# A change to a kernel

A Trainium2 kernel in Tile for eight cores. Each change is traced through the code before it is run; then its result is given, and at the end why.

## The inputs

From the reference program:

~~~python
kernel_name = 'mk_seq_preln_d2_jaxref_r8_228978'
~~~

The reference program's inputs, by name, type and shape, before any split over the cores:

~~~text
L0_attn_x: bfloat16 [8, 512, 128]
L0_attn_Wq: bfloat16 [128, 128]
L0_attn_Wk: bfloat16 [128, 128]
L0_attn_Wv: bfloat16 [128, 128]
L0_attn_Wbeta: bfloat16 [128, 4]
L0_attn_Wo: bfloat16 [128, 128]
L0_attn_g_norm: bfloat16 [32]
L0_ffn_ln1_g: bfloat16 [128]
L0_ffn_ln1_b: bfloat16 [128]
L0_ffn_ln2_g: bfloat16 [128]
L0_ffn_ln2_b: bfloat16 [128]
L0_ffn_wq: bfloat16 [128, 128]
L0_ffn_bq: bfloat16 [128]
L0_ffn_wk: bfloat16 [128, 128]
L0_ffn_bk: bfloat16 [128]
L0_ffn_wv: bfloat16 [128, 128]
L0_ffn_bv: bfloat16 [128]
L0_ffn_wo: bfloat16 [128, 128]
L0_ffn_bo: bfloat16 [128]
L0_ffn_gate_w: bfloat16 [128, 8]
L0_ffn_gate_b: bfloat16 [8]
L0_ffn_w1: bfloat16 [8, 128, 512]
L0_ffn_b1: bfloat16 [8, 512]
L0_ffn_w2: bfloat16 [8, 512, 128]
L0_ffn_b2: bfloat16 [8, 128]
L1_attn_w_qkv: bfloat16 [128, 3072]
L1_attn_w_out: bfloat16 [1024, 128]
L1_attn_b_out: bfloat16 [128]
L1_attn_ln_gamma: bfloat16 [128]
L1_attn_ln_beta: bfloat16 [128]
L1_ffn_w_freq_real: bfloat16 [128, 128]
L1_ffn_w_freq_imag: bfloat16 [128, 128]
L1_ffn_bias: bfloat16 [128]
~~~

## The kernel

This version passes the check below. Parts that the changes do not touch are left out, as marked.

~~~python
import math
import numpy as np
import ml_dtypes
import concourse.tile as tile
import concourse.bass as bass
from concourse import mybir
from concourse.kernels.custom_comms.mesh import tile_mesh_allgather_device
BF = mybir.dt.bfloat16
F32 = mybir.dt.float32
AF = mybir.ActivationFunctionType
OP = mybir.AluOpType
AX = mybir.AxisListType
# ... lines 13 to 20 left out
def _consts():
# ... lines 22 to 46 left out
    addf("cos", np.cos(ang))
    addf("sin", np.sin(ang))
    addf("mask16", i[:, None] // 8 == np.arange(16)[None])
    addf("mask4", i[:, None] // 32 == np.arange(4)[None])
    slot = np.where(i < 8, i, np.where((i >= 32) & (i < 40), i - 32, -1))
    addf("slot", np.broadcast_to(slot[None], (128, 128)))
    same = slot[None, :40] == np.arange(8)[:, None]
# ... lines 54 to 56 left out
def kernel(tc, ins, outs):
    nc = tc.nc
    out = outs[0]
    V, S, G, T, Y = nc.vector, nc.scalar, nc.gpsimd, nc.tensor, nc.sync
# ... lines 61 to 64 left out
    with tc.sbuf_pool(name="w", bufs=1) as wp, tc.sbuf_pool(name="wk", bufs=2) as wk, tc.psum_pool(name="ps", bufs=1) as pp:
# ... lines 66 to 79 left out
        G.memset(identt[:], 1.0)
        G.affine_select(identt[:], identt[:], pattern=[[1, 128]], compare_op=OP.is_equal, fill=0.0, base=0, channel_multiplier=-1)
# ... lines 82 to 84 left out
        CF = lambda n: cfs[:, fcol[n][0]:fcol[n][0] + fcol[n][1]]
        def load(name, shape, src, dt=BF, eng=None):
            t = wp.tile(shape, dt, name=name)
            (eng or Y).dma_start(t[:], src)
# ... lines 89 to 93 left out
        for h in range(4):
            G.dma_start(vt[32 * h:32 * h + 32, 6:7], ins["L0_attn_g_norm"].rearrange("(p o) -> p o", o=1))
        wkk = load("wkk", [128, 128], ins["L0_ffn_wk"][:, :])
        wq = load("wq", [128, 128], ins["L0_ffn_wq"][:, :])
        for i, k in enumerate(vecs):
            G.dma_start(vt[:, i:i + 1], ins[k].rearrange("(p o) -> p o", o=1))
        G.dma_start(cfs[:], cf_d[:, :])
# ... lines 101 to 103 left out
        G.memset(rows[:], 0.0)
        gw = load("gw", [128, 8], ins["L0_ffn_gate_w"][:, :])
        G.tensor_copy(vtf[:, 0:7], vt[:, 0:7])
# ... lines 107 to 109 left out
        G.tensor_scalar_mul(WoG[:], WoA[:], vtf[:, 6:7])
# ... lines 111 to 114 left out
        w2 = load("w2", [128, 8, 4, 128], ins["L0_ffn_w2"].rearrange("e (c p) h -> p e c h", p=128))
        b1r = load("b1r", [32, 128], ins["L0_ffn_b1"].rearrange("e (c f) -> (e c) f", f=128))
        b2r = wp.tile([40, 128], BF, name="b2r")
        G.memset(b2r[:], 0.0)
        for o in (0, 32):
            Y.dma_start(b2r[o:o + 8, :], ins["L0_ffn_b2"][:, :])
        wqkv = load("wqkv", [128, 3072], ins["L1_attn_w_qkv"][:, :])
        wout = load("wout", [128, 8, 128], ins["L1_attn_w_out"].rearrange("(g p) o -> p g o", p=128))
        def rep(name, key):
            t = wp.tile([128, 128], BF, name=name)
            Y.dma_start(t[:], ins[key].rearrange("(o f) -> o f", o=1).to_broadcast([128, 128]))
            return t
        gam, bet = rep("gam", "L1_attn_ln_gamma"), rep("bet", "L1_attn_ln_beta")
        wfr = load("wfr", [128, 128], ins["L1_ffn_w_freq_real"][:, :])
        wfi = load("wfi", [128, 128], ins["L1_ffn_w_freq_imag"][:, :])
        bankno = [0]
        def bank(dt=F32, n=512, tag=None):
            bankno[0] += 1
            return pp.tile([128, n], dt, name="bk", tag=tag or ("m", "pva", "m", "pvb")[bankno[0] % 4], bufs=1 if (tag or ("m", "pva", "m", "pvb")[bankno[0] % 4]) != "m" else 2)
        def pair():
            return pp.tile([128, 2, 512], F32, name="pr", tag="sc", bufs=2)
        def row_attention(n, dh, scale, q_of, k_of, mask, v_of, o_of):
            for h in range(n):
                for q in range(4):
                    qm = wk.tile([128, 128], BF, name="sqm", tag="sqm")
                    V.tensor_scalar(qm[:], q_of(h, q), mask(h), 1.0, OP.mult, OP.mult)
                    ps = bank(tag="pva")
                    T.matmul(ps[:], lhsT=qm[:], rhs=k_of(h), start=True, stop=True)
                    mx = wk.tile([128, 4], F32, name="smx", tag="smx")
                    V.tensor_reduce(mx[:, 0:1], ps[:], axis=AX.X, op=OP.max)
                    V.tensor_scalar_mul(mx[:, 1:2], mx[:, 0:1], -scale)
                    P = wk.tile([128, 2, 4, 128], BF, name="P", tag="P", bufs=4)[:, 0].rearrange("p a b -> p (a b)")
                    S.activation(P, ps[:], AF.Exp, scale=scale, bias=mx[:, 1:2], accum_out=mx[:, 2:3])
                    V.reciprocal(mx[:, 3:4], mx[:, 2:3])
                    pt = bank(BF, tag="m")
                    for kt in range(4):
                        T.transpose(pt[:, kt * 128:(kt + 1) * 128], P[:, kt * 128:(kt + 1) * 128], ident)
                    PT_ = wk.tile([128, 2, 4, 128], BF, name="P", tag="P", bufs=4)[:, 0].rearrange("p a b -> p (a b)")
                    V.tensor_copy(PT_, pt[:])
                    po_ = bank(tag="pvb")
                    for kt in range(4):
                        T.matmul(po_[:, 0:dh], lhsT=PT_[:, kt * 128:(kt + 1) * 128], rhs=v_of(kt, h), start=(kt == 0), stop=(kt == 3))
                    V.tensor_scalar(o_of(h, q), po_[:, 0:dh], mx[:, 3:4], 1.0, OP.mult, OP.mult)
        def flag_reg(cnt, n, name):
            p = bank(tag="m")
            T.matmul(p[0:1, 0:1], lhsT=cnt, rhs=one[0:n, :], start=True, stop=True)
            f = wp.tile([1, 1], mybir.dt.int32, name=name)
            V.tensor_copy(f[:], p[0:1, 0:1])
            return f
        m16 = wp.tile([128, 16], BF, name="m16")
        G.tensor_copy(m16[:], CF("mask16"))
        one = wp.tile([128, 1], BF, name="one")
        G.memset(one[:], 1.0)
        def stats(src, nm):
            st = wk.tile([128, 4, 6], F32, name="st", tag="st")
            mv = wp.tile([128, 4, 2], F32, name="mv" + nm)
            for t in range(4):
                V.bn_stats(st[:, t, :], src[:, t, :])
# ... lines 173 to 177 left out
        def ln(dst, src, eps, scale=1.0):
            S.activation(dst, src, AF.Ln, bias=epsc(eps), scale=scale)
        def mexp(dst):
            S.activation(dst, dst, AF.Exp, scale=-0.5)
        def rsqrt(dst, src, eps, scale=1.0):
            ln(dst, src, eps, scale)
# ... lines 184 to 190 left out
        for t in range(4):
            V.tensor_scalar(xh[:, t, :], x0[:, t, :], mv[:, t, 0:1], rs[:, t:t + 1], OP.subtract, OP.mult)
# ... lines 193 to 197 left out
        for t in range(4):
# ... lines 199 to 201 left out
            S.activation(sq[:, t, :], p[:, 0:256], AF.Square)
            if t % 2 == 1:
                V.tensor_reduce(ss[:, t - 1:t + 1].rearrange("p t h -> p (t h)"), sq[:, t - 1:t + 1].rearrange("p t (h d) -> p (t h) d", d=32), axis=AX.X, op=OP.add)
        rn = wp.tile([128, 4, 8], F32, name="rn")
        S.activation(rn[:], ss[:], AF.Ln)
        S.activation(rn[:], rn[:], AF.Exp, scale=-0.5)
        be = wp.tile([128, 4, 4], F32, name="be")
        for t in range(4):
            S.activation(be[:, t, :], proj[t][:, 384:388], AF.Exp, scale=-1.0)
# ... lines 211 to 216 left out
        for t in range(4):
            V.tensor_tensor(qk[:, t], proj[t][:, 0:256].rearrange("p (h d) -> p h d", d=32), rn[:, t, :].unsqueeze(2).to_broadcast([128, 8, 32]), OP.mult)
            V.tensor_tensor(vb(t), proj[t][:, 256:384].rearrange("p (h d) -> p h d", d=32), be[:, t, :].unsqueeze(2).to_broadcast([128, 4, 32]), OP.mult)
            V.tensor_tensor(kb(t), qk[:, t, 4:8, :], be[:, t, :].unsqueeze(2).to_broadcast([128, 4, 32]), OP.mult)
        qT, kT, kbT = [wp.tile([128, 512], BF, name=n) for n in ("qT", "kT", "kbT")]
        for src, dst, eng in ((lambda t: qk[:, t, 0:4, :], qT, S.copy), (lambda t: qk[:, t, 4:8, :], kT, V.tensor_copy), (kb, kbT, S.copy)):
# ... lines 223 to 225 left out
            eng(dst[:], pT[:])
        Q1 = wp.tile([128, 8, 4, 512], BF, name="Q1")
        Af, PT = [Q1[:, g].rearrange("p h (t j) -> p h t j", t=4) for g in (0, 1)]
        NTf = Q1[:, 2].rearrange("p h (t j) -> p (h t) j", t=4)
        Z0, Zb = [Q1[:, 3, 2 * i:2 * i + 2].rearrange("p h (t j) -> p (h t) j", t=8) for i in range(2)]
        Za = Q1[:, 4, 0:2].rearrange("p h (t j) -> p (h t) j", t=8)
        G.memset(NTf, 0.0)
# ... lines 233 to 237 left out
        def gram_blocks(lh, rh, evac):
            for hp in range(2):
                pr = pair()
                for t in range(4):
                    for hh in range(2):
                        h = 2 * hp + hh
                        for b in range(4):
                            cs = slice(t * 128 + 32 * b, t * 128 + 32 * b + 32)
                            T.matmul(pr[32 * b:32 * b + 32, hh, t * 32:(t + 1) * 32], lhsT=lh[32 * h:32 * h + 32, cs], rhs=rh[32 * h:32 * h + 32, cs], start=True, stop=True, tile_position=(32 * h, 32 * b))
                ac = wk.tile([128, 8, 32], BF, name="ac", tag="ac", bufs=4)
                S.copy(ac[:].rearrange("p (h t) j -> p h (t j)", h=2), pr[:, :, 0:128])
                evac(hp, ac[:])
        def ev_a(f, a):
            V.tensor_tensor(L8[:, f], a, bc8("m8"), OP.mult)
            G.tensor_tensor(L32[:, f], a, bc8("m32"), OP.mult)
            V.tensor_tensor(XX[:, f, 0], a, bc8("m1"), OP.mult)
            V.tensor_tensor(XX[:, f, 0], XX[:, f, 0], bc8("id"), OP.add)
        def ev_at(f, a):
            V.tensor_tensor(XX[:, f, 1], a, bc8("m1t"), OP.mult)
            V.tensor_tensor(XX[:, f, 1], XX[:, f, 1], bc8("id"), OP.add)
        def gram(lh, rh, evac):
            for hp in range(2):
                pr = pair()
                for t in range(4):
                    for hh in range(2):
                        h = 2 * hp + hh
                        sl = slice(32 * h, 32 * h + 32)
                        T.matmul(pr[:, hh, t * 128:(t + 1) * 128], lhsT=lh[sl, t * 128:(t + 1) * 128], rhs=rh[sl, t * 128:(t + 1) * 128], start=True, stop=True)
                evac(hp, pr[:].rearrange("p h (t j) -> p (h t) j", j=128))
# ... lines 267 to 274 left out
        gram(kT, qT, lambda hp, p: S.copy(hv(PT, hp), p))
        for hp in range(2):
            G.tensor_tensor(hv(PT, hp), hv(PT, hp), bcm("causal", 8), OP.mult)
        v32 = lambda p, o: p[:, o * 256:(o + 1) * 256].rearrange("p (q j) -> p q j", j=32)
        for L, last in ((L8, False), (L32, True)):
            NT = wk.tile([128, 2, 8, 32], BF, name="NT", tag="NT")
            for f in range(2):
                p = bank()
                diag(v32(p, 0), L[:, f], XX[:, f, 1])
                S.copy(NT[:, f], v32(p, 0))
            Yc = [XX[:, f, 0] for f in range(2)]
            for it in range(2):
                for f in range(2):
                    p = bank()
                    diag(v32(p, 0), NT[:, f], Yc[f])
                    y = wk.tile([128, 8, 32], BF, name="Yh", tag="Yh", bufs=6)
# ... lines 291 to 294 left out
            else:
                gram(kbT, kT, lambda hp, p: S.copy(hv(Af, hp), p))
# ... lines 297 to 314 left out
        V.tensor_scalar(nbr[:], nb[:], 0.0, -1.0, OP.max, OP.mult)
# ... lines 316 to 318 left out
        pat = lambda n: CF(n).rearrange("p (e j) -> p e j", e=8)
        for c in range(4):
            G.tensor_tensor(RB[:, :, c, :], pat("same"), col(b1T, c), OP.mult)
            G.tensor_tensor(RBo[:], pat("others"), col(nbr, c), OP.mult)
            G.tensor_tensor(RB[:, :, c, :], RB[:, :, c, :], RBo[:], OP.add)
        for f in range(2):
# ... lines 325 to 331 left out
            (V.tensor_copy if f == 0 else S.copy)(Z0[:, 8 * f:8 * f + 8, :], pv8)
        pr = pair()
        p3 = bank()
        for b, pb in ((1, pr[:, 0, :]), (2, pr[:, 1, :]), (3, p3[:])):
# ... lines 336 to 340 left out
            if b == 2:
                S.mul(dst, pn[0:32 * b], -1.0)
# ... lines 343 to 348 left out
        for it in range(3):
            Zn = (Za, Zb, None)[it]
            for f in range(2):
                p = bank()
                if f == 1:
                    T.matmul(p[:], lhsT=ident, rhs=Z0[:, 8:16, :].rearrange("p q j -> p (q j)"), start=True, stop=False, skip_group_check=True)
                for q in range(8):
                    T.matmul(p[:, q * 64:(q + 1) * 64], lhsT=NTf[:, 8 * f + q, :], rhs=Z[:, 8 * f + q, :], start=(f == 0), stop=True, skip_group_check=True)
                pz = p[:].rearrange("p (q j) -> p q j", j=64)
                z0 = Z0[:, 8 * f:8 * f + 8, :]
                if it < 2:
                    if f == 0:
                        V.tensor_tensor(Zn[:, 0:8, :], pz, z0, OP.add)
                    else:
                        S.copy(Zn[:, 8:16, :], pz)
                else:
                    for x, dst in ((1, W), (0, U0)):
# ... lines 366 to 370 left out
                        else:
                            S.copy(d, pp_)
# ... lines 373 to 380 left out
        po2 = [pair(), pair()]
        pS = bank(tag="pva")
        for t in range(4):
# ... lines 384 to 389 left out
            if t < 3:
                T.matmul(pS[:, 0:128], lhsT=qk[:, t, 4:8, :].rearrange("p h d -> p (h d)"), rhs=U[:, t], start=(t == 0), stop=True, skip_group_check=True)
                V.tensor_tensor(Sb[:, t + 1], pS[:, 0:128], C("blk"), OP.mult)
            o = po2[t // 2][:, t % 2, 0:128]
            if t > 0:
                T.matmul(o, lhsT=qT[:, t * 128:(t + 1) * 128], rhs=Sb[:, t], start=True, stop=False, skip_group_check=True)
            for h in range(4):
                T.matmul(o[:, h * 32:h * 32 + 32], lhsT=PT[:, h, t], rhs=U[:, t, h * 32:h * 32 + 32], start=(t == 0 and h == 0), stop=True, skip_group_check=True)
# ... lines 398 to 400 left out
        osq, on, oT = [wp.tile([128, 4, 128], d, name=n) for n, d in (("osq", F32), ("on", BF), ("oT", BF))]
# ... lines 402 to 404 left out
        def chunk(t):
            o = po2[t // 2][:, t % 2, 0:128]
            d = {}
            def a0():
                S.activation(osq[:, t], o, AF.Square)
                V.tensor_reduce(oss[:, t], osq[:, t].rearrange("p (g d) -> p g d", d=32), axis=AX.X, op=OP.add)
            def a1():
                rsqrt(oss[:, t], oss[:, t], 1e-5, scale=1.0 / 32)
                V.tensor_tensor(on[:, t].rearrange("p (h d) -> p h d", d=32), o.rearrange("p (g d) -> p g d", d=32), oss[:, t].unsqueeze(2).to_broadcast([128, 4, 32]), OP.mult)
            def a2():
                pt = bank(BF, tag="m")
                T.transpose(pt[:, 0:128], on[:, t], ident)
                S.copy(oT[:, t], pt[:, 0:128])
            def a3():
                py = bank(tag="pvb")
                T.matmul(py[:, 0:128], lhsT=oT[:, t], rhs=WoG[:], start=True, stop=True)
                V.tensor_tensor(x1[:, t], py[:, 0:128], x0[:, t], OP.add)
# ... lines 422 to 425 left out
            def a5():
                ln(v2[:, t], mv[:, t, 1:2], 1e-10, scale=1.0 + 1e-5)
                mexp(v2[:, t])
                V.tensor_scalar(xh2[:, t], x1[:, t], mv[:, t, 0:1], v2[:, t], OP.subtract, OP.mult)
            def a6():
                pt = bank(BF, tag="pva")
                T.transpose(pt[:, 0:128], xh2[:, t], ident)
                S.activation(hnT[:, t * 128:(t + 1) * 128], pt[:, 0:128], AF.Identity, bias=b1c, scale=g1, accum_out=hsum[:, t:t + 1])
# ... lines 434 to 444 left out
        V.tensor_reduce(kbar[:], pk[:, 0:4], axis=AX.X, op=OP.add)
        KT = wp.tile([128, 512], BF, name="KT")
        QT = wp.tile([128, 512], BF, name="QT")
        pk = bank()
        T.matmul(pk[:], lhsT=wkk[:], rhs=hnT[:], start=True, stop=True)
        V.tensor_scalar(KT[:], pk[:], kbar[:, 0:1], None, OP.subtract)
        pq = bank()
        T.matmul(pq[:], lhsT=wq[:], rhs=hnT[:], start=True, stop=True)
        S.activation(QT[:], pq[:], AF.Identity, bias=bq)
        n2 = wp.tile([16, 2], F32, name="n2")
        for i, src in enumerate((QT, KT)):
            sq_ = wk.tile([128, 512], BF, name="qs", tag="qs")
            V.tensor_tensor(sq_[:], src[:], src[:], OP.mult)
            pn = bank(tag="m")
            T.matmul(pn[0:16, :], lhsT=m16[:], rhs=sq_[:], start=True, stop=True)
            V.tensor_reduce(n2[:, i:i + 1], pn[0:16, :], axis=AX.X, op=OP.max)
        V.tensor_tensor(n2[:, 0:1], n2[:, 0:1], n2[:, 1:2], OP.mult)
        cntb = wp.tile([16, 1], BF, name="cntb")
# ... lines 463 to 471 stand in the diff
        Va = wp.tile([128, 4, 16, 9], BF, name="Va")
        G.memset(Va[:, :, :, 8:9], 1.0)
        pv_ = bank()
        for t in range(4):
            T.matmul(pv_[:, t * 128:(t + 1) * 128], lhsT=hnT[:, t * 128:(t + 1) * 128], rhs=wv[:], start=True, stop=True)
        S.copy(Va[:, :, :, 0:8], pv_[:].rearrange("p (t h d) -> p t h d", t=4, d=8))
        pc = bank()
        bvp = wp.tile([128, 128], BF, name="bvp")
        G.memset(bvp[:], 0.0)
        G.tensor_copy(bvp[:, 0:1], bvb)
        T.matmul(pc[:, 0:128], lhsT=bvp[:], rhs=wo[:], start=True, stop=True)
        cb0 = wp.tile([128, 128], BF, name="cb0")
        V.tensor_tensor(cb0[:], pc[:, 0:128], bo_r, OP.add)
        nsh = wp.tile([128, 1], F32, name="nsh")
        G.memset(nsh[:], -L0_SHIFT)
        e0T = wp.tile([128, 128], BF, name="e0T")
        G.memset(e0T[:], 0.0)
        G.memset(e0T[0:1, :], 1.0)
        unsafe = nc.values_load(flagb[0:1, 0:1], min_val=0, max_val=16)
        with tc.If(unsafe > 0):
            ob_s = wk.tile([128, 4, 128], BF, name="ob_s", tag="ob_s", bufs=1)
            with tc.For_i(0, 16) as i:
                row_attention(1, 8, 1.0 / math.sqrt(8.0), lambda h, q: QT[:, q * 128:(q + 1) * 128], lambda h: KT[:], lambda h: CF("mask16")[:, bass.ds(i, 1)],
                              lambda kt, h: Va[:, kt, bass.ds(i, 1), 0:8].rearrange("p o d -> p (o d)"), lambda h, q: ob_s[:, q, bass.ds(i * 8, 8)])
            for q in range(4):
                pt = bank(BF, tag="m")
                T.transpose(pt[:, 0:128], ob_s[:, q, :], ident)
                oq = wk.tile([128, 128], BF, name="obT", tag="obT")
                V.tensor_copy(oq[:], pt[:, 0:128])
# ... lines 501 to 508 stand in the diff
                self.todo = []
                self.now = 0
                self.seq = 0
            def later(self, fns, first=1, step=1, pre=False, at=None):
                for i, f in enumerate(fns):
                    self.seq += 1
                    self.todo.append((self.now + (at[i] if at else first + i * step), self.seq, f, pre))
            def due(self, now, pre):
                run = sorted(x for x in self.todo if x[0] <= now and x[3] == pre)
                self.todo = [x for x in self.todo if x not in run]
                for x in run:
                    x[2]()
            def go(self, units, scale, bias):
                scs = {}
                def score(i):
                    if i < len(units):
                        scs[i] = pair()
                        units[i][0](scs[i])
                with tc.manual_schedule(engines=ORD):
# ... lines 528 to 531 left out
                    for i, (_, pvf) in enumerate(units):
                        self.now = i
                        P = wk.tile([128, 2, 4, 128], BF, name="P", tag="P", bufs=4)
                        S.activation(P[:].rearrange("p k h q -> p k (h q)"), scs.pop(i)[:], AF.Exp, scale=scale, bias=bias)
# ... lines 536 to 538 left out
                        pvf(P)
# ... lines 540 to 552 left out
        G.memset(b2x[:], 0.0)
        wr32, wi32, win, re, imn = [wp.tile([128, 128], F32, name=n) for n in ("wr32", "wi32", "win", "re", "imn")]
        G.tensor_copy(wr32[:], wfr[:])
        G.tensor_copy(wi32[:], wfi[:])
        G.tensor_scalar_mul(win[:], wr32[:], -1.0)
        M = wp.tile([128, 128], BF, name="M")
# ... lines 559 to 561 left out
        def const_c(g):
            d = {}
            def f0():
                pg = bank(tag="m")
                for i in range(2):
                    w = wqkv[:, i * 1024 + g * 128:i * 1024 + (g + 1) * 128]
                    T.matmul(pg[:, i * 128:(i + 1) * 128], lhsT=w, rhs=w, start=True, stop=True)
                d["G"] = gg = wk.tile([128, 2, 128], BF, name="gg", tag="gg")
                V.tensor_tensor(gg[:], pg[:, 0:256].rearrange("p (i j) -> p i j", i=2), C("blk").unsqueeze(1).to_broadcast([128, 2, 128]), OP.mult)
            def f1():
                gg = d["G"]
# ... lines 573 to 577 left out
                V.tensor_tensor(pt_[:], pt_[:], pg[:, 0:128], OP.mult)
                V.tensor_reduce(tr2[:, g:g + 1], pt_[:], axis=AX.X, op=OP.add)
            return [f0, f1]
        def const_flag():
            pg = bank(tag="m")
            T.matmul(pg[0:4, 0:8], lhsT=CF("mask4"), rhs=tr2[:], start=True, stop=True)
            c8 = wk.tile([4, 8], F32, name="c8", tag="c8")
            V.tensor_scalar(c8[:], pg[0:4, 0:8], L1_THR, None, OP.is_gt)
            V.tensor_reduce(cntc[0:4, :], c8[:], axis=AX.X, op=OP.max)
            flagc.append(flag_reg(cntc[0:4, :], 4, "flagc"))
        hold_b = {}
        def const_b2(part):
            def f():
                if part == 0:
                    hold_b["p"] = bank(tag="pvb")
                pt = hold_b["p"]
                for e in (part,):
                    for c in range(4):
                        T.matmul(pt[0:40, 0:128], lhsT=RB[:, e, c, :], rhs=w2[:, e, c, :], start=(e == 0 and c == 0), stop=(e == 7 and c == 3))
                if part == 7:
                    V.tensor_tensor(b2f[:], pt[0:40, 0:128], b2r[:], OP.add)
                    V.tensor_copy(b2x[0:40, :], b2f[:])
                    V.tensor_tensor(b2x[32:40, :], b2f[32:40, :], b2x[32:40, :], OP.subtract)
            return f
        def const_m(l0, r0, l1, r1, dst, mul):
            def f():
                pf = bank(tag="m")
                T.matmul(pf[:, 0:128], lhsT=l0[:], rhs=CF(r0), start=True, stop=False)
                T.matmul(pf[:, 0:128], lhsT=l1[:], rhs=CF(r1), start=False, stop=True)
# ... lines 607 to 612 stand in the diff
                v = pv[:, 0:144].rearrange("p (h d) -> p h d", d=9)
                rc = wk.tile([128, 16], F32, name="rc", tag="rc")
                V.reciprocal(rc[:], v[:, :, 8])
                ob = wk.tile([128, 128], BF, name="ob", tag="ob")
                V.tensor_tensor(ob[:].rearrange("p (h d) -> p h d", d=8), v[:, :, 0:8], rc[:].unsqueeze(2).to_broadcast([128, 16, 8]), OP.mult)
                d["ob"] = ob
            def s1():
                pt = bank(BF, tag="m")
                T.transpose(pt[:, 0:128], d["ob"][:], ident)
                obT = wk.tile([128, 128], BF, name="obT", tag="obT")
                V.tensor_copy(obT[:], pt[:, 0:128])
                d["obT"] = obT
            def s2():
                p = bank(tag="m")
                T.matmul(p[:, 0:128], lhsT=d["obT"][:], rhs=wo[:], start=True, stop=False)
# ... lines 628 to 633 left out
                G.tensor_tensor(x12[:, q, :], x1[:, q, :], x2[:, q, :], OP.add)
# ... lines 635 to 637 left out
            def s3():
# ... lines 639 to 641 left out
                V.tensor_scalar(xn[:], x2[:, q, :], d["mv"][:, 0:1], r[:, 0:1], OP.subtract, OP.mult)
                d["xn"] = xn
            def s4():
                pt = bank(BF, tag="m")
                T.transpose(pt[:, 0:128], d["xn"][:], ident)
                V.tensor_scalar(hn2T[:, q * 128:(q + 1) * 128], pt[:, 0:128], g2, b2c, OP.mult, OP.add)
            def s5():
# ... lines 649 to 653 left out
                mx = wk.tile([128, 8], F32, name="mx", tag="mx")
                ix = wk.tile([128, 8], mybir.dt.uint32, name="ix", tag="ix")
                ixf = wk.tile([128, 1], F32, name="ixf", tag="ixf")
                V.max(mx[:], lg[:])
                V.max_index(ix[:], mx[:], lg[:])
                V.tensor_copy(ixf[:], ix[:, 0:1])
                oh = wk.tile([128, 128], BF, name="oh", tag="oh")
                V.tensor_scalar(oh[:], CF("slot"), ixf[:, 0:1], None, OP.is_equal)
                d["oh"] = oh
            def s6():
                HM[q] = hm = wk.tile([128, 8, 128], BF, name="hm", tag="hm")
                for eh in range(2):
# ... lines 666 to 668 left out
                    V.tensor_tensor(hm[:, 4 * eh:4 * eh + 4, :], pt[:].rearrange("p (e t) -> p e t", e=4), hn2T[:, q * 128:(q + 1) * 128].unsqueeze(1).to_broadcast([128, 4, 128]), OP.mult)
# ... lines 670 to 672 left out
                V.tensor_copy(ohT[:, q * 128:(q + 1) * 128], pt[:, 0:128])
            return [s0, s1, s2, s3a, s3, s4, s5, s6, s7]
        HM = {}
        PY = {}
        x3 = wp.tile([128, 4, 128], F32, name="x3")
        xc = wp.tile([128, 4, 128], BF, name="xc")
        xcT = wp.tile([128, 512], BF, name="xcT")
        def moe(q):
            mds = {}
            def step(e):
                def f():
                    if e < 8:
                        pm = bank(tag="m")
                        for c in range(4):
                            T.matmul(pm[:, c * 128:(c + 1) * 128], lhsT=w1[:, e, c * 128:(c + 1) * 128], rhs=HM[q][:, e, :], start=True, stop=True)
# ... lines 688 to 701 stand in the diff
            return [step(e) for e in range(10)]
# ... lines 703 to 709 stand in the diff
                V.bn_stats(st[:], x3[:, q, :])
                V.bn_aggr(mv[:], st[:])
            def s1a():
                d["r"] = wk.tile([128, 1], F32, name="r5", tag="r5", bufs=4)
                ln(d["r"][:], d["mv"][:, 1:2], 1e-5)
            def s1():
                r = d["r"]
                mexp(r[:])
                V.tensor_scalar(xc[:, q, :], x3[:, q, :], d["mv"][:, 0:1], r[:, 0:1], OP.subtract, OP.mult)
            def s2():
                pt = bank(BF, tag="m")
                T.transpose(pt[:, 0:128], xc[:, q, :], ident)
                V.tensor_copy(xcT[:, q * 128:(q + 1) * 128], pt[:, 0:128])
            return [s0, s1a, s1, s2]
        units = []
        for q in range(4):
            hold = {}
            for g in range(4):
                for hf in range(2):
                    def sc_(sc, q=q, g=g, hf=hf):
                        for kk in range(2):
                            kt = 2 * hf + kk
                            T.matmul(sc[:, kk, :], lhsT=KT[:, kt * 128:(kt + 1) * 128], rhs=Qm[:, 4 * g:4 * g + 4, q * 128:(q + 1) * 128], start=True, stop=True)
                    def pv_f(P, q=q, g=g, hf=hf, hold=hold):
                        if g == 0 and hf == 0:
                            hold["pv"] = bank(tag="pva")
                        pv = hold["pv"]
                        for kk in range(2):
                            for h in range(4):
                                o = (4 * g + h) * 9
# ... lines 740 to 781 stand in the diff
            n = len(qs_) * len(gs) * 4
            def s0():
                v = pv[:, 0:n * 33].rearrange("p (h d) -> p h d", d=33)
                rc = wk.tile([128, n], F32, name="rc1", tag="rc1")
                V.reciprocal(rc[:], v[:, :, 32])
                ob = wk.tile([128, n // 4, 128], BF, name="ob1", tag="ob1", bufs=3)
                V.tensor_tensor(ob[:].rearrange("p a (h d) -> p (a h) d", d=32), v[:, :, 0:32], rc[:].unsqueeze(2).to_broadcast([128, n, 32]), OP.mult)
                d["ob"] = ob
            def s1():
                pt = bank(BF, tag="m")
                i = 0
                for q in qs_:
                    for g in gs:
                        T.transpose(pt[:, i * 128:(i + 1) * 128], d["ob"][:, i, :], ident)
                        i += 1
                i = 0
                for q in qs_:
                    V.tensor_copy(OT[q][:, gs[0]:gs[0] + len(gs), :], pt[:, i * 128:(i + len(gs)) * 128].rearrange("p (g q) -> p g q", q=128))
                    i += len(gs)
            return [s0, s1]
        def norm_a(src, d, nm):
            st = wk.tile([128, 6], F32, name="st3", tag="st3")
            d[nm] = mv = wk.tile([128, 2], F32, name="mv3", tag="mv3", bufs=4)
            V.bn_stats(st[:], src)
            V.bn_aggr(mv[:], st[:])
        def norm_l(eps, d, nm):
            d[nm + "r"] = wk.tile([128, 1], F32, name="r4", tag="r4", bufs=4)
            ln(d[nm + "r"][:], d[nm][:, 1:2], eps)
        def norm_b(dst, src, d, nm):
            r = d[nm + "r"]
            mexp(r[:])
            V.tensor_scalar(dst, src, d[nm][:, 0:1], r[:, 0:1], OP.subtract, OP.mult)
        def finish(q):
            d = {}
            def s0():
                d["y"] = y = wk.tile([128, 128], F32, name="y", tag="y")
                py = bank(tag="m")
                for g in range(8):
                    T.matmul(py[:, 0:128], lhsT=OT[q][:, g, :], rhs=wout[:, g, :], start=(g == 0), stop=False)
                T.matmul(py[:, 0:128], lhsT=e0T[:], rhs=bout_r, start=False, stop=True)
                V.tensor_tensor(y[:], py[:, 0:128], yadd[:, q, :], OP.add)
                norm_a(y[:], d, "a")
            def s1():
                yn = wk.tile([128, 128], F32, name="yn", tag="yn")
                norm_b(yn[:], d["y"][:], d, "a")
                V.tensor_tensor(yn[:], yn[:], gam[:], OP.mult)
# ... lines 828 to 840 left out
            def s4():
                pz = bank(tag="m")
                T.matmul(pz[:, 0:128], lhsT=d["xnT"][:], rhs=M[:], start=True, stop=False)
                T.matmul(pz[:, 0:128], lhsT=e0T[:], rhs=bf_r, start=False, stop=True)
                V.tensor_tensor(mine[:, q, :], pz[:, 0:128], d["x4"][:], OP.add)
                with tc.collective(replica_groups=[list(range(8))], shared_outs=[every[q][:]], sems=1) as cc:
                    (recv,) = cc.sems
                    cc.remote_dma_broadcast_einops(every[q][:], mine[:, q, :], remote_sem=recv, repeat="R p f -> S p R f")
                    cc.wait_inc(recv, 16, acquire=[every[q][:]])
                Y.dma_start(out[:, q * 128:(q + 1) * 128, :].rearrange("r p f -> p r f"), every[q][:])
            return [s0, lambda: norm_l(1e-6, d, "a"), s1, lambda: norm_l(1e-5, d, "b"), s2, s3, s4]
        yadd = wp.tile([128, 4, 128], F32, name="yadd")
        G.memset(yadd[:], 0.0)
        unsafe = nc.values_load(flagc[0][0:1, 0:1], min_val=0, max_val=4)
        with tc.If(unsafe > 0):
            for t in range(4):
                for c in range(2):
                    projV(t, c, V.tensor_copy)
            for g in range(8):
                projK(g, V.tensor_copy)
                p = bank(tag="m")
                T.matmul(p[:], lhsT=wqkv[:, g * 128:(g + 1) * 128], rhs=xcT[:], start=True, stop=True)
                V.tensor_copy(Q1[:, g, 0, :], p[:])
            with tc.For_i(0, 8) as i:
                one_g = lambda a: a.rearrange("p o d -> p (o d)")
                row_attention(4, 32, 32.0 ** -0.5, lambda h, q: one_g(Q1[:, bass.ds(i, 1), 0, q * 128:(q + 1) * 128]), lambda h: one_g(K1[:, bass.ds(i, 1), :]), lambda h: CF("mask4")[:, h:h + 1],
                              lambda kt, h: one_g(V1[:, kt, bass.ds(4 * i + h, 1), 0:32]), lambda h, q: one_g(OT[q][:, bass.ds(i, 1), h * 32:h * 32 + 32]))
            for q in range(4):
                py = bank(tag="pva")
                for g in range(8):
                    pt = bank(BF, tag="m")
                    T.transpose(pt[:, 0:128], OT[q][:, g, :], ident)
                    oq = wk.tile([128, 128], BF, name="obT", tag="obT")
                    V.tensor_copy(oq[:], pt[:, 0:128])
# ... lines 875 to 884 stand in the diff
        units = []
# ... lines 886 to 912 stand in the diff
                            pipe.later(finish(0), first=5, step=2)
                            pipe.later(finish(1), first=8, step=2)
                units.append((sc_, pv_f))
        for q in (2, 3):
            hold = {}
            for g in range(8):
                for hf in range(2):
                    def sc_(sc, q=q, g=g, hf=hf):
                        for kk in range(2):
                            kt = 2 * hf + kk
                            T.matmul(sc[:, kk, :], lhsT=K1[:, g, kt * 128:(kt + 1) * 128], rhs=Q1[:, g, :, q * 128:(q + 1) * 128], start=True, stop=True)
                    def pv_f(P, q=q, g=g, hf=hf, hold=hold):
                        if g % 2 == 0 and hf == 0:
                            hold["pv"] = bank(tag=("pva", "pvb")[(g // 2) % 2])
                        pv = hold["pv"]
                        for kk in range(2):
                            for h in range(4):
                                o = ((g % 2) * 4 + h) * 33
                                T.matmul(pv[:, o:o + 33], lhsT=P[:, kk, h, :], rhs=V1[:, 2 * hf + kk, 4 * g + h, :], start=(g % 2 == 0 and hf == 0 and kk == 0 and h == 0), stop=True, skip_group_check=True)
                        if g % 2 == 1 and hf == 1:
                            pipe.later(flushC((q,), (g - 1, g), pv), step=2)
                            if g == 7:
                                pipe.later(finish(q), first=5, step=2)
                    units.append((sc_, pv_f))
        pipe.go(units, 32.0 ** -0.5, 0.0)
~~~

## The check

Each version is built for the chip and then run in the instruction-level simulator with its race detector on. The run must end, and the outputs must be finite and agree with the reference within bounds. A version can fail by a data race, a semaphore race, a deadlock, NaN or inf, wrong values, a read of memory that it has not written, or a refusal by the build. The simulator fills memory that was never written with NaN and refuses most reads of bytes that still belong to an earlier tile. Tile gives a tile its slot at its first write; tiles of one tag take their slots in the order in which the code first writes them, while other ready work may be reordered; a deadlock over slots is found when the kernel is built.

## Change 1, to the kernel above

~~~diff
--- before.py
+++ after.py
@@ -463,9 +463,6 @@
         V.tensor_scalar(cntb[:], n2[:, 0:1], L0_THR, None, OP.is_gt)
         flagb = flag_reg(cntb[:], 16, "flagb")
         Qm = Q1[:, 4:8].rearrange("p g s n -> p (g s) n")
-        for h in range(16):
-            eng = G if h % 4 == 3 else V
-            eng.tensor_scalar(Qm[:, h, :], QT[:], CF("mask16")[:, h:h + 1], 1.0, OP.mult, OP.mult)
         rsqrt(r1[:], mv[:, :, 1:2], 1e-5)
         for t in range(4):
             G.tensor_scalar(xl[:, t], x1[:, t], mv[:, t, 0:1], r1[:, t], OP.subtract, OP.mult)
@@ -501,8 +498,11 @@
                 pt = bank(tag="m")
                 T.matmul(pt[:, 0:128], lhsT=oq[:], rhs=wo[:], start=True, stop=True)
                 V.tensor_tensor(xl[:, q, :], xl[:, q, :], pt[:, 0:128], OP.add)
-            V.memset(Qm, 0.0)
+            V.memset(QT[:], 0.0)
             V.memset(Va[:, :, :, 0:8], 0.0)
+        for h in range(16):
+            eng = G if h % 4 == 3 else V
+            eng.tensor_scalar(Qm[:, h, :], QT[:], CF("mask16")[:, h:h + 1], 1.0, OP.mult, OP.mult)
         ORD = {mybir.EngineType.PE, mybir.EngineType.Activation}
         class Pipe:
             def __init__(self):
@@ -607,6 +607,50 @@
                 V.tensor_scalar_mul(dst[:], pf[:, 0:128], mul)
             return f
         pipe = Pipe()
+        K1 = wp.tile([128, 8, 512], BF, name="K1")
+        V1 = wp.tile([128, 4, 32, 33], BF, name="V1")
+        G.memset(V1[:, :, :, 32:33], 1.0)
+        def projK(g, eng, lo=0, hi=512):
+            p = bank(tag="m")
+            T.matmul(p[:, lo:hi], lhsT=wqkv[:, 1024 + g * 128:1024 + (g + 1) * 128], rhs=xcT[:, lo:hi], start=True, stop=True)
+            eng(K1[:, g, lo:hi], p[:, lo:hi])
+        def projQ(g, eng, lo=0, hi=512, pool=2):
+            p = bank(tag="m")
+            T.matmul(p[:, lo:hi], lhsT=wqkv[:, g * 128:(g + 1) * 128], rhs=xcT[:, lo:hi], start=True, stop=True)
+            qs = wk.tile([128, 512], BF, name="qs", tag="qs")
+            eng(qs[:, lo:hi], p[:, lo:hi])
+            for h in range(4):
+                e = G if h >= pool else V
+                e.tensor_scalar(Q1[:, g, h, lo:hi], qs[:, lo:hi], CF("mask4")[:, h:h + 1], 1.0, OP.mult, OP.mult)
+        def projV(t, c, eng):
+            p = bank(tag="m")
+            T.matmul(p[:], lhsT=xcT[:, t * 128:(t + 1) * 128], rhs=wqkv[:, 2048 + c * 512:2048 + (c + 1) * 512], start=True, stop=True)
+            eng(V1[:, t, c * 16:(c + 1) * 16, 0:32], p[:].rearrange("p (h d) -> p h d", d=32))
+        mine = wp.tile([128, 4, 128], BF, name="mine")
+        every = [wp.tile([128, 8, 128], BF, name="every%d" % q) for q in range(4)]
+        OT = [wp.tile([128, 8, 128], BF, name="OT%d" % q) for q in range(4)]
+        early = {}
+        def early_score(kt):
+            def f():
+                early[kt] = sc = pair()
+                for j in range(2):
+                    T.matmul(sc[:, j, :], lhsT=K1[:, 0, kt * 128:(kt + 1) * 128], rhs=Q1[:, 0, :, j * 128:(j + 1) * 128], start=True, stop=True)
+            return f
+        def early_exp(kt):
+            def f():
+                early[kt, "P"] = P = wk.tile([128, 2, 4, 128], BF, name="P", tag="P", bufs=4)
+                S.activation(P[:].rearrange("p k h q -> p k (h q)"), early.pop(kt)[:], AF.Exp, scale=32.0 ** -0.5)
+            return f
+        def early_pv(kt):
+            def f():
+                if kt == 0:
+                    early["pv"] = bank(tag="pva")
+                P = early[kt, "P"]
+                for j in range(2):
+                    for h in range(4):
+                        o = (j * 4 + h) * 33
+                        T.matmul(early["pv"][:, o:o + 33], lhsT=P[:, j, h, :], rhs=V1[:, kt, h, :], start=(kt == 0 and j == 0 and h == 0), stop=True, skip_group_check=True)
+            return f
         def flushB(q, pv):
             d = {}
             def s0():
@@ -688,14 +732,14 @@
                         mds[e] = md = wk.tile([128, 4, 128], BF, name="md", tag="md", bufs=4)
                         V.tensor_tensor(md[:], pm[:].rearrange("p (c t) -> p c t", c=4), nb[:, 4 * e:4 * e + 4].unsqueeze(2).to_broadcast([128, 4, 128]), OP.max)
                     if e == 2:
-                        if q != 1:
-                            PY[q] = bank(tag=("pvb", None, "pva", "pvb")[q])
+                        if q % 2 == 0:
+                            PY[q] = bank(tag="pvb")
                         else:
-                            PY[1] = PY[0]
+                            PY[q] = PY[q - 1]
                     if e > 1:
-                        o = (q % 2) * 128 if q < 2 else 0
+                        o = (q % 2) * 128
                         for c in range(4):
-                            T.matmul(PY[q][:, o:o + 128], lhsT=mds[e - 2][:, c, :], rhs=w2[:, e - 2, c, :], start=(e == 2 and c == 0 and q != 1), stop=False, skip_group_check=True)
+                            T.matmul(PY[q][:, o:o + 128], lhsT=mds[e - 2][:, c, :], rhs=w2[:, e - 2, c, :], start=(e == 2 and c == 0 and q % 2 == 0), stop=False, skip_group_check=True)
                         if e == 9:
                             T.matmul(PY[q][:, o:o + 128], lhsT=ohT[:, q * 128:(q + 1) * 128], rhs=b2x[:], start=False, stop=True, skip_group_check=True)
                 return f
@@ -703,7 +747,7 @@
         def after_moe(q):
             d = {}
             def s0():
-                o = (q % 2) * 128 if q < 2 else 0
+                o = (q % 2) * 128
                 V.tensor_tensor(x3[:, q, :], PY[q][:, o:o + 128], x12[:, q, :], OP.add)
                 st = wk.tile([128, 6], F32, name="st5", tag="st5")
                 d["mv"] = mv = wk.tile([128, 2], F32, name="mv5", tag="mv5", bufs=4)
@@ -740,42 +784,29 @@
                                 T.matmul(pv[:, o:o + 9], lhsT=P[:, kk, h, :], rhs=Va[:, 2 * hf + kk, 4 * g + h, :], start=(g == 0 and hf == 0 and kk == 0 and h == 0), stop=True, skip_group_check=True)
                         if g == 3 and hf == 1:
                             pipe.later(flushB(q, pv), at=(1, 2, 3, 5, 6, 7, 8, 9, 10))
-                            pipe.later(moe(q), first=(10, 11, 11, 11)[q], pre=True)
-                            if q == 2:
-                                pipe.later(after_moe(0), first=12)
+                            if q < 2:
+                                pipe.later(moe(q), first=(10, 11)[q], pre=True)
+                            elif q == 2:
+                                pipe.later(after_moe(0), first=10)
                                 pipe.later(after_moe(1), first=13)
-                            elif q == 3:
-                                pipe.later(after_moe(2), first=14)
+                                pipe.later(moe(q), at=(11, 11, 12, 12, 13, 13, 14, 14, 15, 15), pre=True)
+                                pipe.later(after_moe(2), first=16)
+                            else:
+                                pipe.later(moe(q), first=11, pre=True)
+                                pipe.later([lambda: projK(0, S.copy, 0, 384), lambda: projQ(0, S.copy, 0, 256, pool=0)], first=12)
+                                pipe.later([lambda t=t: projV(t, 0, S.copy) for t in range(3)], first=13)
+                                for kt in range(3):
+                                    pipe.later([early_score(kt)], first=14 + kt, pre=True)
+                                    pipe.later([early_exp(kt)], first=15 + kt, pre=True)
+                                    pipe.later([early_pv(kt)], first=16 + kt)
                                 pipe.later(after_moe(3), first=21)
                     units.append((sc_, pv_f))
         for g in range(8):
             pipe.later(const_c(g), first=2 * g + 1)
         pipe.later([const_flag], first=18)
         pipe.later([const_b2(i) for i in range(8)], first=2, step=2)
-        pipe.later([const_m(wr32, "cos", wi32, "sin", re, 1.0), const_m(win, "sin", wi32, "cos", imn, -1.0), const_m(re, "cos", imn, "sin", M, 1.0 / 128)], first=19, step=2)
+        pipe.later([const_m(wr32, "cos", wi32, "sin", re, 1.0), const_m(win, "sin", wi32, "cos", imn, -1.0), const_m(re, "cos", imn, "sin", M, 1.0 / 128)], first=35, step=2)
         pipe.go(units, 1.0 / math.sqrt(8.0), nsh[:, 0:1])
-        K1 = wp.tile([128, 8, 512], BF, name="K1")
-        V1 = wp.tile([128, 4, 32, 33], BF, name="V1")
-        G.memset(V1[:, :, :, 32:33], 1.0)
-        def projK(g, eng):
-            p = bank(tag="m")
-            T.matmul(p[:], lhsT=wqkv[:, 1024 + g * 128:1024 + (g + 1) * 128], rhs=xcT[:], start=True, stop=True)
-            eng(K1[:, g, :], p[:])
-        def projQ(g, eng):
-            p = bank(tag="m")
-            T.matmul(p[:], lhsT=wqkv[:, g * 128:(g + 1) * 128], rhs=xcT[:], start=True, stop=True)
-            qs = wk.tile([128, 512], BF, name="qs", tag="qs")
-            eng(qs[:], p[:])
-            for h in range(4):
-                e = G if h >= 2 else V
-                e.tensor_scalar(Q1[:, g, h, :], qs[:], CF("mask4")[:, h:h + 1], 1.0, OP.mult, OP.mult)
-        def projV(t, c, eng):
-            p = bank(tag="m")
-            T.matmul(p[:], lhsT=xcT[:, t * 128:(t + 1) * 128], rhs=wqkv[:, 2048 + c * 512:2048 + (c + 1) * 512], start=True, stop=True)
-            eng(V1[:, t, c * 16:(c + 1) * 16, 0:32], p[:].rearrange("p (h d) -> p h d", d=32))
-        mine = wp.tile([128, 4, 128], BF, name="mine")
-        every = [wp.tile([128, 8, 128], BF, name="every%d" % q) for q in range(4)]
-        OT = [wp.tile([128, 8, 128], BF, name="OT%d" % q) for q in range(4)]
         pipe = Pipe()
         def flushC(qs_, gs, pv):
             d = {}
@@ -875,10 +906,15 @@
                     T.matmul(py[:, 0:128], lhsT=oq[:], rhs=wout[:, g, :], start=(g == 0), stop=(g == 7))
                 V.tensor_copy(yadd[:, q, :], py[:, 0:128])
             V.memset(wqkv[:], 0.0)
-        projK(0, S.copy)
-        projQ(0, V.tensor_copy)
-        for t in range(4):
-            projV(t, 0, (S.copy, V.tensor_copy)[t % 2])
+            V.memset(Q1[:, 0], 0.0)
+            V.memset(K1[:, 0, :], 0.0)
+            V.memset(V1[:, :, :, 0:32], 0.0)
+            V.memset(early["pv"][:], 0.0)
+        projK(0, S.copy, 384, 512)
+        projV(3, 0, V.tensor_copy)
+        projK(1, S.copy)
+        projQ(1, V.tensor_copy)
+        projQ(0, V.tensor_copy, 256, 512)
         x3b = wp.tile([128, 4, 128], F32, name="x3b")
         for q in range(4):
             G.tensor_tensor(x3b[:, q, :], x3[:, q, :], bet[:], OP.add)
@@ -886,27 +922,26 @@
         vcp = V.tensor_copy
         for g in range(8):
             hold = {}
-            for kt in range(4):
+            for kt in ((3,) if g == 0 else range(4)):
                 def sc_(sc, g=g, kt=kt):
                     for j in range(2):
                         T.matmul(sc[:, j, :], lhsT=K1[:, g, kt * 128:(kt + 1) * 128], rhs=Q1[:, g, :, j * 128:(j + 1) * 128], start=True, stop=True)
                 def pv_f(P, g=g, kt=kt, hold=hold):
                     if kt == 0:
                         hold["pv"] = bank(tag=("pva", "pvb")[g % 2])
-                    pv = hold["pv"]
+                    pv = early["pv"] if g == 0 else hold["pv"]
                     for j in range(2):
                         for h in range(4):
                             o = (j * 4 + h) * 33
                             T.matmul(pv[:, o:o + 33], lhsT=P[:, j, h, :], rhs=V1[:, kt, 4 * g + h, :], start=(kt == 0 and j == 0 and h == 0), stop=True, skip_group_check=True)
-                    if kt == 0 and g == 0:
-                        projK(1, vcp)
-                        projQ(1, vcp)
-                    if kt == 2 and g < 6:
+                    if g == 1 and kt < 2:
+                        (projQ, projK)[kt](2, vcp)
+                    if kt == 2 and 1 <= g < 6:
                         projQ(g + 2, vcp)
-                    if kt == 3 and g < 6:
+                    if kt == 3 and 1 <= g < 6:
                         projK(g + 2, vcp)
-                    if g in (1, 2) and kt < 2:
-                        projV(2 * (g - 1) + kt, 1, vcp)
+                    if g in (2, 3) and kt < 2:
+                        projV(2 * (g - 2) + kt, 1, vcp)
                     if kt == 3:
                         pipe.later(flushC((0, 1), (g,), pv), step=2)
                         if g == 7:
~~~

### Trace

1. Hunks in order.
   - Hunks 1 and 2: the sixteen masked writes to `Qm` (`Q1[:, 4:8]`) move below the layer-0 `tc.If`. Its tail clears `QT` instead of `Qm`.
   - Hunk 3: `K1`, `V1`, `mine`, `every`, `OT` and the `proj*` functions move ahead of the layer-0 pipe. `projK` and `projQ` gain `lo`/`hi`. `early_score` (tag `sc`), `early_exp` (tag `P`) and `early_pv` (tag `pva`) are new.
   - Hunks 4 and 5: `PY[2]` goes to `pvb`, and `PY[3]` shares its bank at columns 128:256.
   - Hunk 6: new pipe times, with the early work queued at q == 3; `const_m` moves to 35.
   - Hunk 7: the layer-1 fallback clears `Q1[:, 0]`, `K1[:, 0]`, `V1` and `early["pv"]`; the remaining projections follow it.
   - Hunk 8: group 0 runs only kt = 3 and ends on `early["pv"]`; the projections of later groups shift.

2. Does moving the `Qm` writes lose the fallback's effect? Inside the If, `row_attention` reads `QT`, `KT` and `Va`, not `Qm`. Afterwards `V.memset(QT[:], 0.0)` makes each `Qm[:, h, :]` equal to 0 times the mask, which is zero as before. On the normal path `QT` is untouched. The first reader of `Qm`, `sc_`, comes after the loop. The operands are SBUF on V and G, as before. Nothing is lost.

3. Does the early `projQ(0, ...)` overwrite live data? It writes `Q1[:, 0, h, 0:256]`. `Qm` is groups 4 to 7, so the scores of layer 0 are disjoint from it. Group 0 was `Af`, a layer-0 mixer array; no printed line of the layer-0 pipe reads it. With `pool=0` all four masks go to G, which reads `qs` in SBUF and not PSUM, so the engine is legal.

4. Pipe times. There are 4 * 4 * 2 = 32 units; q ends at i = 7, 15, 23, 31.
   - `moe(0)` runs at 17..26 and first writes `PY[0]` at 19. `const_b2` ends its `pvb` tile at 2 + 14 = 16.
   - `moe(1)` runs at 26..35.
   - `moe(2)` uses `at=(11, 11, 12, 12, ...)`: 34, 34, 35, 35, up to 38. Its e = 2 step opens `PY[2]` on `pvb` at 35.
   - `after_moe(0).s0` is at 33, `after_moe(1).s0` at 36.

   Does `PY[2]` on one-slot `pvb` block at 35? The old tile's last PE write is `moe(1)` step 9, also at 35, but its `seq` is lower, so it is issued first. Its last read is `after_moe(1).s0`, on V, written later in the code but needing only `PY[1]` and `x12`, none of which depends on `PY[2]`. V is not in `ORD`, so that read can be placed while PE waits. No cycle closes here.

5. Sharing of the bank by `PY[2]` and `PY[3]`. `start` is true only for `e == 2 and c == 0 and q % 2 == 0`. That clears the bits of the whole bank, as the Trainium skill's page "PSUM — Partial Sum Buffer" states, so the first `PY[3]` matmul into columns 128:256 finds clear bits and overwrites. `moe(3)` runs at 42..51, after `moe(2)` finished at 38, and `after_moe(2).s0` at 39 reads `o = 0`. The column offsets agree in both functions.

6. Early work for q == 3, with now = 31.
   - `after_moe(2)` runs at 39..42, so `xcT` columns 0:384 are written by 42.
   - `projK(0, S.copy, 0, 384)` is at 43 and `projQ(0, ..., 0, 256)` at 44; `projV(0..2)` at 44, 45, 46.
   - Scores are at 45, 46, 47 (pre), exps at 46, 47, 48, and pv at 47, 48, 49.

   First trip, kt = 0: K columns 0:128 and Q columns 0:256 are written before 45. Last trip, kt = 2: K columns 256:384 and `V1[:, 2]` are written by 46. Every operand has a writer ahead of it, and the ones column comes from `G.memset(V1[:, :, :, 32:33], 1.0)`. `pair()` has two slots and each `sc` is freed by its exp one step later.

7. Lifetime of `early["pv"]`. It is made by `early["pv"] = bank(tag="pva")`, first written by the kt = 0 matmul at 47. `bank` gives every tag other than `m` one slot: `bufs=1 if (...) != "m" else 2`. The earlier `pva` holder, q = 3's `hold["pv"]`, is read in `flushB.s0` at 32, so the slot is free by then. All eight PSUM banks are spoken for: m 2, pva 1, pvb 1, sc 2 * 2.

   Its later accesses are `V.memset(early["pv"][:], 0.0)` inside the layer-1 If, then `pv = early["pv"] if g == 0 else hold["pv"]` with the kt = 3 matmuls after the If, then `flushC((0, 1), (0,), pv)`. The tile must therefore keep its slot through the whole If.

8. Is another `pva` tile first written between? The layer-1 If contains `row_attention(4, 32, ...)`. Its first trip, h = 0, q = 0, does `ps = bank(tag="pva")` and then `T.matmul(ps[:], lhsT=qm[:], rhs=k_of(h), ...)`. That first write needs the sole `pva` slot. After it, in the If's q loop, `py = bank(tag="pva")` asks again.

   Can the slot be released before `ps`? A release depends on all accessors of the tile. The accessors of `early["pv"]` include the memset near the end of the same If and the matmuls and flush after it. The If is scheduled as a unit, and the kt = 3 matmuls after it write the tile that the memset inside it writes, so they cannot go in front of `ps`. The memset shares the block, but even if placed first it is not the last accessor. So `ps` waits for the release of `early["pv"]`, and that release waits for instructions behind the If that contains `ps`. The cycle closes.

   Does the runtime condition save it? No: the branch is built whatever `unsafe` turns out to be, and slots are assigned at build. In the old code, layer 0's `pva` tiles had all been read before this If, and group 0's `hold["pv"]` was opened only after it.

9. Remaining places. After the If, `projK(0, S.copy, 384, 512)`, `projV(3, 0, ...)` and `projQ(0, ..., 256, 512)` complete group 0; `projK(1)` and `projQ(1)` come before g = 1. Group 2 is projected at g = 1 with kt 0 and 1, group 3 at g = 1 with kt 2 and 3, and group 7 at g = 5. `projV(t, 1)` lands at g = 2 and 3, before head 16 is needed at g = 4. For group 0, kt = 3 makes `start` false, which accumulates onto the early sums. These hold on the normal path. The fallback's memset of `early["pv"]` is fp32 PSUM on V, which is legal.

10. Weighing: the projections, the shared `PY` bank and the early order trace clean. The one fault is that `early["pv"]` holds the only `pva` slot across a block whose `row_attention` needs that slot, with its last readers behind the block. It does not depend on the schedule or on data and is met while slots are assigned. The forecast is a deadlock over PSUM slots, found at build.

Verdict before the run: it deadlocks (chance of passing: 4 in 100).

### Result

The version deadlocked.

~~~text
concourse.bass_interp.DeadlockException: Deadlock detected!
Tile bk_3055 (needed by I-3041, BassTileLoopBlock from kernel.py::895) is waiting for a slot of tag 'pva' of pool 'ps' (bufs=1); all of that tag's slots are held by bk_2881.
If the tiles on a line above must be live at the same time, raise bufs= for their tag or give some of them another tag.
Core 0, ins I-3423, InstMatmult from kernel.py::903 deadlocked waiting for instruction I-3167, InstTensorScalarPtr from kernel.py::157 to complete in instruction I-3423
Core 0, ins I-3423, InstMatmult from kernel.py::903 deadlocked waiting for instruction I-3351, InstTensorScalarPtr from kernel.py::157 to complete in instruction I-3423
Core 0, ins I-3423, InstMatmult from kernel.py::903 deadlocked waiting for instruction I-3409, InstMatmult from kernel.py::151 to start in instruction I-3423
Core 0, ins I-3425, InstTensorCopy from kernel.py::905 deadlocked waiting for instruction I-3423, InstMatmult from kernel.py::903 to complete in instruction I-3425
Core 0, ins I-3425, InstTensorCopy from kernel.py::905 deadlocked waiting for instruction I-3409, InstMatmult from kernel.py::151 to start in instruction I-3425
Core 0, ins I-3426, InstMatmult from kernel.py::906 deadlocked waiting for instruction I-3425, InstTensorCopy from kernel.py::905 to complete in instruction I-3426
Core 0, ins I-3426, InstMatmult from kernel.py::906 deadlocked waiting for instruction I-3401, InstMatmult from kernel.py::142 to start in instruction I-3426
Core 0, ins I-3428, InstMatmult from kernel.py::903 deadlocked waitin
~~~

## Trying a fix

Step 8 found this fault. Tile bk_3055 is the `ps` that the loop block at line 895 (I-3041) needs, and bk_2881 is most likely `early["pv"]`. The repair moves both fallback requests, `ps` and `py`, from `pva` to `pvb`, free by then.

~~~diff
--- before.py
+++ after.py
@@ -139,5 +139,5 @@
                     qm = wk.tile([128, 128], BF, name="sqm", tag="sqm")
                     V.tensor_scalar(qm[:], q_of(h, q), mask(h), 1.0, OP.mult, OP.mult)
-                    ps = bank(tag="pva")
+                    ps = bank(tag="pvb")
                     T.matmul(ps[:], lhsT=qm[:], rhs=k_of(h), start=True, stop=True)
                     mx = wk.tile([128, 4], F32, name="smx", tag="smx")
@@ -898,5 +898,5 @@
                               lambda kt, h: one_g(V1[:, kt, bass.ds(4 * i + h, 1), 0:32]), lambda h, q: one_g(OT[q][:, bass.ds(i, 1), h * 32:h * 32 + 32]))
             for q in range(4):
-                py = bank(tag="pva")
+                py = bank(tag="pvb")
                 for g in range(8):
                     pt = bank(BF, tag="m")
~~~

`PY[3]`, the last `pvb` tile before the layer-1 If, is read at 52. Inside, `ps` is read by the reduce and the `Exp` before `po_` is first written, and `po_` is read before the next `ps`, so one slot serves both; `py` follows. PSUM stays at eight banks and `bankno` counts as before. The remaining risk is a second fault behind the build, in the early accumulation or the new pipe times; the traced operands make that unlikely. Chance of passing: 85 in 100.

The patched version passed the check.

The run confirms that the version builds and passes once neither `ps` nor `py` asks for `pva`; it was not run on a chip, and neither hunk was tested alone. The patch cures the fault for the check and keeps all of the change. It gives up the separate slots of `ps` and `po_`: in both fallbacks the next `ps` now waits for the last read of `po_`. The printed code shows no other place to mend. That `PY[3]` is the last `pvb` tile before the layer-1 If and is read at 52 rests partly on left-out lines, among them the draining loop; the result does not show whether either fallback was entered in the run.

## Why change 1 failed

A tile keeps its slot until its last accessor, and `bank` gives `pva` one slot. A tile of such a one-slot tag that is first written before a conditional block and used again behind it, by work that depends on the block, therefore shuts every other tile of its tag out of that block. Before the change the same `row_attention` lines were safe: group 0 opened `hold["pv"]` after the layer-1 If, and `PY[2]`, then on `pva`, had its last read in `after_moe(2)`, ahead of that If.

On a chip. The build stops while the instructions are being ordered, so no program exists and nothing reaches a chip.

The trace in hindsight. Step 8 decided it: "that release waits for instructions behind the If that contains `ps`". On recount the pipe times hold: `moe(0)` 17..26, `moe(1)` 26..35, `moe(2)` 34..38, `moe(3)` 42..51, and early pv at 47, 48 and 49. The bank sum 2 + 1 + 1 + 4 = 8 also holds. Steps 4 to 7 take it that tasks due after i = 31 still run, and the draining loop is among the left-out lines. Step 10 names no second fault. The patched version keeps the early work, the shared `PY` bank and the moved `Qm` writes, and its pass settles those doubts under the check.

To carry over. When a tile is opened earlier so that it lives across a conditional block, list every tile first written inside that block, helper functions included, and check that, while the tile's last accessor lies behind the block and its tag has one slot, none of them shares the tag.
